# A change to a kernel

A Trainium2 kernel in raw Bass. Each change is traced through the code before it is run; then its result is given, and at the end why.

## The inputs

The reference program's inputs, by name, type and shape:

~~~text
L0_attn_x: float32 [8, 512, 512]
L0_attn_w_attn: float32 [512, 1536]
L0_attn_b_attn: float32 [1536]
L0_attn_w_proj: float32 [512, 512]
L0_attn_b_proj: float32 [512]
L0_ffn_w_fc: float32 [2048, 512]
L0_ffn_w_proj: float32 [512, 2048]
~~~

## The kernel

This version passes the check below. Parts that the changes do not touch are left out, as marked.

~~~python
import numpy as np
from contextlib import ExitStack
import concourse.bass as bass
from concourse import mybir
BATCHES, T, E, HEADS = 8, 512, 512, 16
HD = E // HEADS
F = 4 * E
PARTS = 128
TB = T // PARTS
EC = E // PARTS
FC = F // PARTS
VW = 2 * HD + 1
THETA = 10000.0
W_UP = 16.0
S_UP = W_UP * W_UP
# ... lines 16 to 18 left out
ATTN_SCALE = float(E) ** -0.5
PROJ_K = ATTN_SCALE / S_UP
P_UP = 1.0 / (PROJ_K * BIAS_UP)
EPS_LN, EPS_BIT = 1e-5, 1e-6
NEG = -1.0e30
# ... lines 24 to 38 stand in the diff
    for u in range(FC):
        uses += [("up", u)] if prev else []
# ... lines 41 to 54 left out
N_SETUP = len(general_plan(False, True, True, True))
# ... lines 56 to 61 stand in the diff
    if isinstance(j, int) and j == BATCHES:
        return N_FIRST + N_SETUP + N_USUAL * (BATCHES - 2) + N_NO_NEXT
# ... lines 64 to 68 left out
def need(eng, semaphore, count):
    if not isinstance(count, int) or count > 0:
        eng.wait_ge(semaphore, count)
def build(nc, x, w_attn, b_attn, w_proj, b_proj, w_fc, w_down, rope, out):
# ... lines 73 to 76 left out
    HI, LO = 0, 1
    x_v = x.rearrange("(r p) e -> p r e", p=PARTS)
    out_v = out.rearrange("(r p) e -> r p e", p=PARTS)
    with ExitStack() as ctx:
        def sb(name, shape, dt):
            return ctx.enter_context(nc.sbuf_tensor(name, shape, dt))
        def sem(name):
            return ctx.enter_context(nc.semaphore(name))
# ... lines 85 to 88 left out
        c_sum = sb("c_sum", [PARTS, E], f32)
# ... lines 90 to 100 left out
        mhalf = sb("mhalf", [PARTS, TB], f32)
        qk = sb("qk", [PARTS, 2, HEADS, T], f16)
# ... lines 103 to 107 left out
        xo = sb("xo", [PARTS, TB, E], f32)
# ... lines 109 to 115 stand in the diff
        r_sum = sb("r_sum", [PARTS, TB], f32)
        mx = sb("mx", [PARTS, PARTS], f32)
        m_f = sb("m_f", [HEADS * TB, PARTS], f32)
        m_half = sb("m_half", [HEADS * TB, 2, PARTS], f16)
        bn = sb("bn", [PARTS, 4, TB, 6], f32)
# ... lines 121 to 124 left out
        shift = sb("shift", [PARTS, 4, TB], f32)
        h_negm = sb("h_negm", [PARTS, TB], f32)
# ... lines 127 to 132 stand in the diff
        theta = sb("theta", [PARTS, 2, 2], f32)
        g_sq = sb("g_sq", [PARTS, 2], f32)
        c_fin = sb("c_fin", [PARTS, 1], f32)
        LX, LP, L1, LF = range(4)
# ... lines 137 to 146 left out
        rot2 = temp[:, 2048:4096].rearrange("p (r n) -> p r n", r=2)
# ... lines 148 to 154 stand in the diff
        score = [ctx.enter_context(nc.psum_tensor(f"score{i}", [PARTS, 512], f32)) for i in range(3)]
# ... lines 156 to 158 left out
        SQ_STEPS = 3 * FC
        H_SUM, H_SQ = 264, 268
        x_in, xres_in = sem("x_in"), sem("xres_in")
        wv_in, wp_in, rope_in, rows_in = sem("wv_in"), sem("wp_in"), sem("rope_in"), sem("rows_in")
        wqk_in = [sem(f"wqk_in{c}") for c in range(EC)]
# ... lines 164 to 170 stand in the diff
            sem(n) for n in ("wv_hi", "wp_hi", "rot_cross", "rot_step", "rot_done", "wqk_hi"))
        w_low, w_ready, bias_step, bias_cols = (sem(n) for n in ("w_low", "w_ready", "bias_step", "bias_cols"))
        g_sums, g_step, g_total, tern_half, tern_ready, sign_full, sign_drained = (
            sem(n) for n in ("g_sums", "g_step", "g_total", "tern_half", "tern_ready", "sign_full", "sign_drained"))
        c_full, c_ready = sem("c_full"), sem("c_ready")
        g_full, g_drained = sem("g_full"), sem("g_drained")
        s_full, s_drained = sem("s_full"), sem("s_drained")
        pv_full, pv_drained = sem("pv_full"), sem("pv_drained")
        down_full, down_drained = sem("down_full"), sem("down_drained")
# ... lines 180 to 185 stand in the diff
            sem(n) for n in ("m_neg", "m_hi", "o_sums", "o_recip", "o_ready", "x1_ready"))
        bn_done = [sem(f"bn_done{i}") for i in range(4)]
        mv_done = [sem(f"mv_done{i}") for i in range(4)]
        ln_terms = [sem(f"ln_terms{i}") for i in range(4)]
        h_step, h_terms = sem("h_step"), sem("h_terms")
        ln_pow = [sem(f"ln_pow{i}") for i in range(4)]
        ln_ready = [sem(f"ln_ready{i}") for i in range(4)]
        sq_step, out_ready = sem("sq_step"), sem("out_ready")
# ... lines 194 to 214 left out
        def _(sp):
# ... lines 216 to 225 left out
            sp.dma_start(b_row, b_attn[:, 0:2 * E]).then_inc(rows_in, 16)
            sp.dma_start(x1[:, :, :], w_proj.rearrange("(c p) n -> p c n", p=PARTS)).then_inc(wp_in, 16)
            sp.wait_ge(w_low, 2 + EC)
# ... lines 229 to 233 left out
            sp.wait_ge(w_ready, 2)
            sp.dma_start(qk[96:98, 1, :, :], t16[96:98, 0, :].unsqueeze(1).to_broadcast([2, HEADS, T])
# ... lines 236 to 266 stand in the diff
                        src = qkn[HD * i:HD * (i + 1), g % 2, :, :]
                        head = qk[:, :, 4 * g + i, :]
# ... lines 269 to 276 stand in the diff
                            sp.wait_ge(down_full, TB * j)
                        if setup:
                            sp.wait_ge(tern_ready, 2 * FC)
                        row = TB * j if isinstance(j, int) else sp.snap(TB * j)
                        sp.dma_start(xres, x_v[:, bass.ds(row, TB), :]).then_inc(xres_in, 16)
# ... lines 282 to 293 stand in the diff
            pe.wait_ge(ident_copy, 3)
# ... lines 295 to 300 left out
            def gamma_total(m):
                pe.wait_ge(g_step, 5 * m + 1)
                if m:
                    pe.wait_ge(sign_drained, FC)
                nc.tensor.matmul(down[:, m:m + 1], ones32[:, :], gt[:, m:m + 1], start=True, stop=True
                                 ).then_inc(g_total, 1)
            def sign_turn(n):
# ... lines 308 to 312 left out
                                             t16[:, n % 2, PARTS * c:PARTS * (c + 1)], ident16[:, :])
# ... lines 314 to 328 stand in the diff
                    return mm
# ... lines 330 to 338 left out
                def hidden_sums(u):
                    drained("up", u)
                    for half in (HI, LO):
                        for tb in range(TB):
                            first, final = u == 0 and half == HI, u == FC - 1 and half == LO
                            mm = nc.tensor.matmul(pv[:, H_SUM + tb:H_SUM + tb + 1],
                                                  hT[:, half, u, PARTS * tb:PARTS * (tb + 1)], ones16[:, 0:1],
                                                  start=first and tb == 0, stop=final, skip_group_check=True)
# ... lines 347 to 353 stand in the diff
                    mm.then_inc(hsq_full, 1)
                def ffn_down(tb, part):
                    if part == 0:
                        need(pe, down_drained, TB * (j - 1) + tb)
                    for u in range(4 * part, 4 * part + 4):
                        for half in (HI, LO):
                            mm = nc.tensor.matmul(down[:, :], hT[:, half, u, PARTS * tb:PARTS * (tb + 1)], t2T[:, u, :],
# ... lines 361 to 371 stand in the diff
                            mm = nc.tensor.matmul(bank[:, at:at + n], qk[0:96, 0, u, PARTS * tb:PARTS * (tb + 1)],
                                                  qk[0:96, 1, u, 0:n], start=(at == 0), stop=True,
                                                  skip_group_check=True)
                            at += n
                        mm.then_inc(s_full, 1)
                def scores(h):
                    def part(bank, at, s, t0, t1, start):
                        return nc.tensor.matmul(bank[:, at:at + t1 - t0], qk[0:98, 1, h, PARTS * s:PARTS * (s + 1)],
                                                qk[0:98, 0, h, t0:t1], start=start, stop=True, skip_group_check=True)
# ... lines 381 to 402 stand in the diff
                            for half in (HI, LO):
# ... lines 404 to 407 left out
                    mm.then_inc(pv_full, 1)
                def x_turn(tb):
                    pe.wait_ge(xn_ready, TB * (j + 1) + tb + 1)
                    bank = claim("xT", tb)
                    turn(bank, lambda c: xn[:, tb % 2, PARTS * c:PARTS * (c + 1)]).then_inc(g_full, 1)
# ... lines 413 to 441 left out
                def x2_turn(tb):
                    pe.wait_ge(xn2_ready, TB * j + tb + 1)
                    bank = claim("x2T", tb)
                    turn(bank, lambda c: xn[:, tb % 2, PARTS * c:PARTS * (c + 1)]).then_inc(g_full, 1)
# ... lines 446 to 467 stand in the diff
                    hidden_sums(FC - 2)
                    hidden_sums(FC - 1)
                if here:
                    scores(0)
# ... lines 472 to 477 stand in the diff
                        values(tb)
                    bias_columns()
                    pe.wait_ge(w_low, 2 + EC)
                for h in range(HEADS):
                    if nxt and h in QK_AT:
                        queries_keys(*QK_AT[h])
                    if setup and h == W2_FROM - 1:
# ... lines 485 to 533 stand in the diff
                    for u in range(FC):
                        mm = nc.tensor.matmul(down[:, :], ones16[:, :], t2T[:, u, :], start=(u == 0), stop=(u == FC - 1))
# ... lines 536 to 538 left out
        def _(act):
            def high(out, in_, bias=None, scale=1.0):
                if bias is None:
                    return nc.scalar.activation(out, in_, ACT.Copy, scale=scale)
# ... lines 543 to 548 stand in the diff
                    return gen[general_bank(j, k)]
                def blocks(bank, n=PARTS):
                    return bank[:, :].rearrange("p (c t) -> p c t", t=n)
# ... lines 552 to 558 stand in the diff
                def x_turned(tb):
                    high(xT[:, HI, :, PARTS * tb:PARTS * (tb + 1)], blocks(filled("xT", tb))).then_inc(xT_hi, 1)
                def values(tb):
                    bank = filled("v", tb)
                    if here and tb == 0:
                        act.wait_ge(pv_full, HEADS * (j + 1))
                    high(v_sb[:, tb, :, 0:HD], blocks(bank, HD)).then_inc(v_hi, 1)
                def queries_keys(g, which):
# ... lines 567 to 569 left out
                    if which == 0:
                        need(act, stacked[(g - 2) % 4], 192 * (j + 1 + (1 if g >= 2 else 0)))
                    high(qkn[:, g % 2, 1 + which, :], bank[:, :], bias=qk_bias[:, EC * which + g:EC * which + g + 1]
# ... lines 573 to 586 stand in the diff
                def copy_y(tb):
# ... lines 588 to 590 left out
                def residual(tb):
                    if tb == 0:
                        act.wait_ge(xres_in, 16 * (j + 1))
                    act.wait_ge(ln_ready[LP], TB * j + tb + 1)
# ... lines 595 to 600 stand in the diff
                def x2_turned(tb):
                    high(x2T[:, HI, :, PARTS * tb:PARTS * (tb + 1)], blocks(filled("x2T", tb))).then_inc(x2T_hi, 1)
# ... lines 603 to 623 left out
                for u in range(FC):
                    if prev:
# ... lines 626 to 636 stand in the diff
                                     ).then_inc(wv_hi, 1)
                        x_turned(X_AT[u])
# ... lines 639 to 642 left out
                if nxt and not here:
                    for c in range(EC):
                        act.wait_ge(rot_done, c + 1)
                        high(wa[:, HI, c, 0:2 * E], rot1[:, c % 2, :], scale=W_UP).then_inc(wqk_hi, 1)
# ... lines 647 to 693 left out
        def _(dve):
# ... lines 695 to 730 left out
            def biases():
                dve.wait_ge(bias_step, 3)
                dve.wait_ge(rot_cross, 2 * EC + 2)
                V.tensor_tensor(b_r1, b_r1, b_r2, ALU.add).then_inc(bias_step, 1)
                dve.wait_ge(bias_cols, 1)
                V.tensor_scalar(qk_bias[:, :], down[:, 0:2 * EC], W_UP, None, ALU.mult).then_inc(w_ready, 1)
            def projection_weights():
                dve.wait_ge(wp_hi, 1)
                for c in range(EC):
                    last_op = V.scalar_tensor_tensor(out=wp[:, LO, c, :], in0=x1[:, c, :], scalar=W_UP,
                                                     in1=wp[:, HI, c, :], op0=ALU.mult, op1=ALU.subtract)
# ... lines 742 to 747 stand in the diff
                    return bank[:, :].rearrange("p (c t) -> p c t", t=n)
                def thresholds(m):
# ... lines 750 to 753 left out
                    s0 = 1 + 5 * m
# ... lines 755 to 763 left out
                    if m == 1:
# ... lines 765 to 767 left out
                        dve.wait_ge(g_step, s0 + 6)
# ... lines 769 to 775 left out
                                           op1=ALU.subtract).then_inc(tern_ready, 1)
# ... lines 777 to 783 stand in the diff
                            n = PARTS * (tb + 1)
                            part = score[i][:, at:at + n]
                            op = V.tensor_tensor_reduce(part, part, mask_rows[:, T - n:T], 1.0, -3.0e38, ALU.add,
                                                        ALU.max, mx[:, TB * u + tb:TB * u + tb + 1])
                            at += n
                        op.then_inc(s_drained, 1)
                def halve_maxima():
                    bank = bank_of("shift", 0)
                    dve.wait_ge(g_full, g0 + G["shift", 0] + 1)
                    V.tensor_scalar(m_f[:, :], bank[0:HEADS * TB, 0:PARTS], -1.0 / ROW_UP, P_LIFT * S_UP / ROW_UP,
                                    ALU.mult, ALU.add).then_inc(m_neg, 1)
                    dve.wait_ge(m_neg, j + 1)
                    V.tensor_copy(m_half[:, HI, :], m_f[:, :]).then_inc(m_hi, 1)
                    dve.wait_ge(m_hi, j + 1)
                    low(m_half[:, LO, :], m_f[:, :], m_half[:, HI, :]).then_inc(g_drained, 1)
                def moments(ln, tb):
# ... lines 800 to 823 stand in the diff
                    V.scalar_tensor_tensor(out=h_var[:, :], in0=pv[:, H_SQ:H_SQ + TB], scalar=1.0 / F,
                                           in1=h_msq[:, :], op0=ALU.mult, op1=ALU.subtract).then_inc(h_step, 1)
                    dve.wait_ge(h_step, 3 * (j - 1) + 3)
                    V.tensor_scalar(e_fin[:, :], h_var[:, :], EPS_BIT, c_fin[:, 0:1], ALU.add, ALU.mult
                                    ).then_inc(h_terms, 1)
# ... lines 829 to 839 stand in the diff
                    n = TB * (j - 1) + tb
                    if tb == 0:
                        dve.wait_ge(h_terms, j)
                    dve.wait_ge(mv_done[LF], n + 1)
                    V.tensor_tensor(veps[:, LF, tb:tb + 1], mv[:, LF, tb, 1:2], e_fin[:, tb:tb + 1], ALU.add
                                    ).then_inc(ln_terms[LF], 1)
# ... lines 846 to 855 left out
                    V.scalar_tensor_tensor(out=qkn[:, g % 2, 3 * which, :], in0=bank_of("qk", (g, which))[:, :],
                                           scalar=qk_bias[:, EC * which + g:EC * which + g + 1],
                                           in1=qkn[:, g % 2, 1 + which, :], op0=ALU.add, op1=ALU.subtract
                                           ).then_inc(g_drained, 1)
# ... lines 860 to 879 left out
                def o_low(tb):
                    dve.wait_ge(oT_hi, TB * j + tb + 1)
                    low(oT[:, tb % 2, LO, :, :], blocks(bank_of("oT", tb)), oT[:, tb % 2, HI, :, :]
                        ).then_inc(g_drained, 1)
                def y_moments(tb):
                    n = TB * j + tb
                    dve.wait_ge(y_copied, n + 1)
                    V.bn_stats(bn[:, LP, tb, :], bank_of("proj", tb)[:, :]).then_inc(g_drained, 1)
# ... lines 888 to 894 stand in the diff
                    V.scalar_tensor_tensor(out=x1[:, tb, :], in0=y_sb[:, tb % 2, :], scalar=rstd[:, LP, tb:tb + 1],
                                           in1=xres[:, tb, :], op0=ALU.mult, op1=ALU.add).then_inc(x1_ready, 1)
                    dve.wait_ge(x1_ready, n + 1)
                    V.bn_stats(bn[:, L1, tb, :], x1[:, tb, :]).then_inc(bn_done[L1], 1)
# ... lines 899 to 911 stand in the diff
                    ternary(0)
# ... lines 913 to 927 stand in the diff
                    if nxt and u in X_AT:
                        x_low(X_AT[u])
                    if setup and u + 2 < FC:
# ... lines 931 to 937 stand in the diff
                    value_weights()
# ... lines 939 to 951 left out
                for h in range(HEADS):
                    if nxt and h in QK_AT:
                        qk_low(*QK_AT[h])
                    if setup and h == W2_FROM - 1:
# ... lines 956 to 968 stand in the diff
                    for u in w2_chunks(setup, h):
                        if u + 2 < FC:
                            ternary(FC + u + 2)
# ... lines 972 to 1025 stand in the diff
            run(dve, iteration)
        @block.gpsimd
        def _(pool):
            P = nc.gpsimd
# ... lines 1030 to 1052 left out
            def crossed(out, w, n):
# ... lines 1054 to 1056 left out
                for k in range(2):
                    sin = s2[:, :, k].unsqueeze(1).to_broadcast([n, 2, E // 2])
                    P.tensor_tensor(o2[:, :, :, k], w2[:, :, :, 1 - k], sin, ALU.mult).then_inc(rot_cross, 1)
            def crossed_weights():
# ... lines 1061 to 1065 left out
                    crossed(rot2[:, c % 2, :], wa_in[:, c, 0:2 * E], PARTS)
                pool.wait_ge(rows_in, 80)
# ... lines 1068 to 1073 stand in the diff
                    P.tensor_tensor(rstd[:, ln, tbs], veps[:, ln, tbs], mhalf[:, 0:width], ALU.pow
                                    ).then_inc(ln_pow[ln], 1)
                    pool.wait_ge(ln_pow[ln], n)
                    P.tensor_tensor(shift[:, ln, tbs], negm[:, ln, tbs], rstd[:, ln, tbs], ALU.mult
                                    ).then_inc(ln_ready[ln], 1)
                def power1(ln, b, tb):
# ... lines 1080 to 1085 stand in the diff
                        pool.wait_ge(sq_step, n)
                    whole = acc_add if u else acc
                    P.tensor_tensor(whole[:, :], hT[:, HI, u, :], hT[:, LO, u, :], ALU.add).then_inc(sq_step, 1)
                    pool.wait_ge(sq_step, n + 1)
                    P.tensor_tensor(whole[:, :], whole[:, :], whole[:, :], ALU.mult).then_inc(sq_step, 1 if u else 2)
                    if u:
                        pool.wait_ge(sq_step, n + 2)
                        P.tensor_tensor(acc[:, :], acc[:, :], acc_add[:, :], ALU.add).then_inc(sq_step, 1)
# ... lines 1094 to 1100 left out
                                    ALU.is_lt).then_inc(tern_half, 1)
# ... lines 1102 to 1114 stand in the diff
                if setup:
# ... lines 1116 to 1156 left out
~~~

## The check

Each version is built for the chip and then run in the instruction-level simulator with its race detector on. The run must end, and the outputs must be finite and agree with the reference within bounds. A version can fail by a data race, a semaphore race, a deadlock, NaN or inf, wrong values, a read of memory that it has not written, or a refusal by the build. The simulator fills memory that was never written with NaN and refuses most reads of bytes that still belong to an earlier tile.

## Change 1, to the kernel above

~~~diff
--- before.py
+++ after.py
@@ -24,15 +24,17 @@
 QK_AT = {1: (0, 0), 2: (0, 1), 3: (1, 0), 4: (1, 1), 7: (2, 0), 8: (2, 1), 11: (3, 0), 12: (3, 1)}
 DOWN_AT = {0: [(1, 0)], 5: [(1, 1), (1, 2)], 6: [(1, 3)], 9: [(2, 0), (2, 1)], 10: [(2, 2), (2, 3)],
            13: [(3, 0), (3, 1)], 14: [(3, 2), (3, 3)]}
-FINAL_AT = {8: 1, 12: 2, 15: 3}
+FINAL_AT = {7: 1, 11: 2, 15: 3}
 SQUARES_AT = 6
-FINISH_AT = {6: 0, 9: 1, 13: 2}
+FINISH_AT = {6: 0, 8: 1, 12: 2}
 W2_FROM = 5
-EARLY = 7
-MAX_AT = {0: 7, 1: 8, 3: 9, 4: 10, 6: 11, 7: 12, 9: 13, 10: 14, 12: 15}
-SHIFT_AT = 14
-X_AT = {8: 0, 10: 1, 12: 2, 14: 3}
-X_NORM_AT = 4
+STEP_MAX = {9: 0, 10: 1, 13: 2, 14: 3}
+LATE_MAX = (4, 5, 6)
+EARLY = len(STEP_MAX) + len(LATE_MAX)
+MAX_AT = {0: 7, 2: 8, 4: 9, 6: 10, 8: 11, 9: 12, 10: 13, 11: 14, 12: 15}
+SHIFT_AT = 13
+X_AT = {7: 0, 9: 1, 11: 2, 14: 3}
+X_NORM_AT = 5
 CONSTS = 13
 def general_plan(prev, here, nxt, setup):
     uses = []
@@ -56,6 +58,18 @@
 N_USUAL = len(general_plan(True, True, True, False))
 N_NO_NEXT = len(general_plan(True, True, False, False))
 AFTER_O = N_USUAL - 1 - general_plan(True, True, True, False)["oT", 3]
+def score_plan(here, nxt):
+    uses = [("max", h) for h in range(EARLY, HEADS)] + [("scores", 0)] if here else []
+    for h in range(HEADS):
+        if nxt and here and h in STEP_MAX:
+            uses.append(("next max", STEP_MAX[h]))
+        if here and h + 1 < HEADS:
+            uses.append(("scores", h + 1))
+    if nxt:
+        uses += [("next max", h) for h in (LATE_MAX if here else range(EARLY))]
+    return {use: 3 * k for k, use in enumerate(uses)}
+def score_base(j):
+    return 0 if isinstance(j, int) and j < 0 else 6 * HEADS * j + 3 * EARLY
 def general_base(j):
     if isinstance(j, int) and j <= 0:
         return 0 if j < 0 else N_FIRST
@@ -109,7 +123,6 @@
         xn = sb("xn", [PARTS, 2, E], f32)
         x1 = sb("x1", [PARTS, TB, E], f32)
         probs = sb("probs", [PARTS, 2, 2, 1280], f16)
-        z = sb("z", [PARTS, E], f32)
         acc = sb("acc", [PARTS, T], f32)
         acc_add = sb("acc_add", [PARTS, T], f32)
         oA = sb("oA", [PARTS, TB, HD], f32)
@@ -127,6 +140,7 @@
         h_msq = sb("h_msq", [PARTS, TB], f32)
         h_var = sb("h_var", [PARTS, TB], f32)
         e_fin = sb("e_fin", [PARTS, TB], f32)
+        spare = sb("spare", [PARTS, 1], f32)
         gs = sb("gs", [PARTS, 2 * EC], f32)
         gt = sb("gt", [PARTS, 2], f32)
         gam = sb("gam", [PARTS, 2], f32)
@@ -148,7 +162,7 @@
         b_row, b_r1, b_r2 = (temp[0:1, 4096 + 1024 * i:5120 + 1024 * i] for i in range(3))
         vb_in, pb_in = temp[:, 7168:7680], temp[:, 7680:8192]
         rope_sb = probs[:, 0, :, :].rearrange("p a n -> p (a n)").bitcast(f32)[:, 0:2 * E]
-        m_stage = z[:, 0:PARTS]
+        m_stage = acc[:, 0:PARTS]
         t16 = acc_add[:, :].bitcast(f16).rearrange("p (r e) -> p r e", r=2)
         below = acc[:, :].bitcast(f16).rearrange("p (r e) -> p r e", r=2)
         x2T_junk = x2T[:, 0, :, :].rearrange("p c t -> p (c t)")
@@ -164,7 +178,7 @@
         wfc_in, wdown_in = ([sem(f"{n}{i}") for i in range(PIECES)] for n in ("wfc_in", "wdown_in"))
         stacked = [sem(f"stacked{g}") for g in range(4)]
         shift_rows = sem("shift_rows")
-        stored = sem("stored")
+        stored = [sem(f"stored{i}") for i in range(2)]
         consts, rows_zero, ident_copy, k_rows = (
             sem(n) for n in ("consts", "rows_zero", "ident_copy", "k_rows"))
         wv_hi, wp_hi, rot_cross, rot_step, rot_done, wqk_hi = (
@@ -180,6 +194,7 @@
         hsum_full, hsq_full = sem("hsum_full"), sem("hsq_full")
         xn_ready, xT_hi, v_hi, qk_hi, h_full, exp_full = (
             sem(n) for n in ("xn_ready", "xT_hi", "v_hi", "qk_hi", "h_full", "exp_full"))
+        gelu_done = sem("gelu_done")
         oT_hi, y_copied, xb_ready, xn2_ready, x2T_hi, fin_ready = (
             sem(n) for n in ("oT_hi", "y_copied", "xb_ready", "xn2_ready", "x2T_hi", "fin_ready"))
         m_neg, m_hi, o_sums, o_recip, o_ready, x1_ready = (
@@ -236,31 +251,32 @@
                          ).then_inc(k_rows, 16)
             def iteration(j, prev, here, nxt, setup):
                 G, g0 = general_plan(prev, here, nxt, setup), general_base(j)
+                S, s0 = score_plan(here, nxt), score_base(j)
                 if nxt and here:
                     row = TB * (j + 1) if isinstance(j, int) else sp.snap(TB * (j + 1))
                     need(sp, xn_ready, TB * (j + 1))
                     if not setup:
                         sp.wait_ge(g_full, g0 - AFTER_O)
                     sp.dma_start(xo[:, :, :], x_v[:, bass.ds(row, TB), :]).then_inc(x_in, 16)
+                if here:
+                    sp.wait_ge(g_drained, g0 + G["shift", 0] + 1)
+                    for half in (HI, LO):
+                        sp.dma_start(qk[96 + half:97 + half, 0, :, :].rearrange("o h (b t) -> o (h b) t", b=TB),
+                                     m_half[:, half, :]).then_inc(shift_rows, 16)
                 if setup:
                     sp.wait_ge(tern_ready, FC)
                     for i in range(PIECES):
                         sp.dma_start(stage[:, len_piece * i:len_piece * (i + 1)], w_down[PARTS * i:PARTS * (i + 1), :]
                                      ).then_inc(wdown_in[i], 16)
-                if here:
-                    sp.wait_ge(g_drained, g0 + G["shift", 0] + 1)
-                    for half in (HI, LO):
-                        sp.dma_start(qk[96 + half:97 + half, 0, :, :].rearrange("o h (b t) -> o (h b) t", b=TB),
-                                     m_half[:, half, :]).then_inc(shift_rows, 16)
                 def store(tb):
                     row = TB * (j - 1) + tb if isinstance(j, int) else sp.snap(TB * (j - 1) + tb)
                     sp.wait_ge(out_ready, TB * (j - 1) + tb + 1)
-                    sp.dma_start(out_v[bass.ds(row, 1), :, :].rearrange("r p e -> p (r e)"), z[:, :]
-                                 ).then_inc(stored, 16)
+                    sp.dma_start(out_v[bass.ds(row, 1), :, :].rearrange("r p e -> p (r e)"), xn[:, tb % 2, :]
+                                 ).then_inc(stored[tb % 2], 16)
                 def stack(g):
                     if here:
                         n = max(4 * g + 3, max(h for h, what in QK_AT.items() if what[0] == g) + 2)
-                        sp.wait_ge(s_full, 96 * j + 48 + 3 * n + 3)
+                        sp.wait_ge(s_full, s0 + S["scores", n] + 3)
                     else:
                         sp.wait_ge(g_drained, g0 + G["qk", (g, 1)] + 1)
                     for i in range(4):
@@ -269,8 +285,6 @@
                         sp.dma_start(head[0:32, :, :], src[:, 1:3, :]).then_inc(stacked[g], 16)
                         sp.dma_start(head[32:64, :, :], src[:, 0:3:2, :]).then_inc(stacked[g], 16)
                         sp.dma_start(head[64:96, :, :], src[:, 1:4:2, :]).then_inc(stacked[g], 16)
-                if prev:
-                    store(0)
                 for g in range(4):
                     if g == 3 and here:
                         if prev:
@@ -282,12 +296,11 @@
                     if nxt:
                         stack(g)
                     if prev:
-                        if g in (0, 1):
-                            store(g + 1)
-                        if g == 3:
-                            store(3)
+                        for tb in ((), (0, 1), (2,), (3,))[g]:
+                            store(tb)
             run(sp, iteration)
-            sp.wait_ge(stored, 16 * TB * BATCHES)
+            for half in stored:
+                sp.wait_ge(half, 16 * 2 * BATCHES)
         @block.tensor
         def _(pe):
             pe.wait_ge(consts, CONSTS)
@@ -314,15 +327,16 @@
                 mm.then_inc(sign_full, 1)
             def iteration(j, prev, here, nxt, setup):
                 G, g0 = general_plan(prev, here, nxt, setup), general_base(j)
+                S, s0 = score_plan(here, nxt), score_base(j)
                 def claim(name, n):
                     k = G[name, n]
                     need(pe, g_drained, g0 + k - 2)
                     return gen[general_bank(j, k)]
                 def drained(name, n):
                     pe.wait_ge(g_drained, g0 + G[name, n] + 1)
-                def claim_score(k):
-                    need(pe, s_drained, 96 * j + k - 2)
-                    return score[k % 3]
+                def claim_score(use, i):
+                    need(pe, s_drained, s0 + S[use] + i - 2)
+                    return score[i]
                 def turn(bank, block, n=EC):
                     for c in range(n):
                         mm = nc.tensor.transpose(bank[:, PARTS * c:PARTS * (c + 1)], block(c), ident32[:, :])
@@ -347,7 +361,7 @@
                     if u == FC - 1:
                         mm.then_inc(hsum_full, 1)
                 def square_sums():
-                    pe.wait_ge(sq_step, SQ_STEPS * j)
+                    pe.wait_ge(sq_step, SQ_STEPS * j if here else SQ_STEPS * (j - 1) + FC - 1)
                     for tb in range(TB):
                         mm = nc.tensor.matmul(pv[:, H_SQ + tb:H_SQ + tb + 1], acc[:, PARTS * tb:PARTS * (tb + 1)],
                                               ones32[:, 0:1], start=True, stop=True)
@@ -361,11 +375,11 @@
                                                   start=(u == 0 and half == HI), stop=(u == FC - 1 and half == LO))
                     if part == 3:
                         mm.then_inc(down_full, 1)
-                def max_pass(u, ahead):
+                def max_pass(u, ahead=0):
                     if u % 4 == 0:
                         pe.wait_ge(stacked[u // 4], 192 * (j + ahead + 1))
                     for i, tbs in enumerate(((3,), (0, 2), (1,))):
-                        bank = claim_score(96 * ahead + 3 * u + i)
+                        bank = claim_score(("next max" if ahead else "max", u), i)
                         at = 0
                         for tb in tbs:
                             n = PARTS * (tb + 1)
@@ -381,22 +395,22 @@
                     if h == 0:
                         pe.wait_ge(k_rows, 16)
                         pe.wait_ge(shift_rows, 32 * (j + 1))
-                    bank = claim_score(48 + 3 * h)
+                    bank = claim_score(("scores", h), 0)
                     nc.tensor.matmul(bank[:, :].rearrange("p (b t) -> p b t", b=TB), identb[:, :],
                                      mask_b[:, :].unsqueeze(1).to_broadcast([PARTS, TB, PARTS]),
                                      start=True, stop=False, skip_group_check=True)
                     for s in range(TB):
                         mm = part(bank, PARTS * s, s, PARTS * s, PARTS * (s + 1), False)
                     mm.then_inc(s_full, 1)
-                    bank = claim_score(48 + 3 * h + 1)
+                    bank = claim_score(("scores", h), 1)
                     part(bank, 0, 0, PARTS, T, True)
                     part(bank, 384, 2, 3 * PARTS, T, False).then_inc(s_full, 1)
-                    bank = claim_score(48 + 3 * h + 2)
+                    bank = claim_score(("scores", h), 2)
                     part(bank, 0, 1, 2 * PARTS, T, True).then_inc(s_full, 1)
                 def weigh(h):
-                    pe.wait_ge(s_drained, 96 * j + 48 + 3 * h + 3)
+                    pe.wait_ge(s_drained, s0 + S["scores", h] + 3)
                     need(pe, pv_drained, HEADS * j + h)
-                    if prev and h == SQUARES_AT:
+                    if prev and here and h == SQUARES_AT:
                         square_sums()
                     for tb in range(TB):
                         for s in range(tb + 1):
@@ -446,22 +460,22 @@
                 if setup:
                     gamma_total(0)
                 for u in range(FC):
-                    if here and u in MAX_AT:
-                        max_pass(MAX_AT[u], 0)
                     if prev:
                         if u == 0:
                             pe.wait_ge(g_drained, g0)
                         up(u)
+                        if u >= 2:
+                            hidden_sums(u - 2)
+                    if here and u in MAX_AT:
+                        max_pass(MAX_AT[u])
                     if setup:
                         sign_turn(u)
                     if here and u == SHIFT_AT:
-                        pe.wait_ge(s_drained, 96 * j + 48)
+                        pe.wait_ge(s_drained, s0 + S["max", HEADS - 1] + 3)
                         bank = claim("shift", 0)
                         nc.tensor.transpose(bank[:, 0:PARTS], mx[:, :], ident32[:, :]).then_inc(g_full, 1)
                     if nxt and u in X_AT:
                         x_turn(X_AT[u])
-                    if prev and u >= 2:
-                        hidden_sums(u - 2)
                 if prev:
                     ffn_down(0, 0)
                     ffn_down(0, 1)
@@ -472,6 +486,8 @@
                 if prev:
                     ffn_down(0, 2)
                     ffn_down(0, 3)
+                    if not here:
+                        square_sums()
                 if nxt and not here:
                     pe.wait_ge(w_low, 2)
                     for tb in range(TB):
@@ -485,49 +501,47 @@
                         gamma_total(1)
                     for u in w2_chunks(setup, h):
                         sign_turn(FC + u)
-                    if prev:
-                        for tb, part in DOWN_AT.get(h, ()):
-                            ffn_down(tb, part)
+                    pieces = DOWN_AT.get(h, ()) if prev else ()
+                    if h and pieces:
+                        ffn_down(*pieces[0])
+                    if here and nxt and h in STEP_MAX:
+                        max_pass(STEP_MAX[h], 1)
+                    for tb, part in pieces[1:]:
+                        ffn_down(tb, part)
                     if here:
                         if h + 1 < HEADS:
                             scores(h + 1)
                         elif nxt:
                             values(0)
                         weigh(h)
-                    elif prev and h == SQUARES_AT:
-                        square_sums()
+                    if h == 0 and pieces:
+                        ffn_down(*pieces[0])
                 if nxt and not here:
                     for u in range(EARLY):
                         max_pass(u, 1)
                 if here:
                     if nxt:
-                        max_pass(0, 1)
                         values(1)
                     o_turn(0)
-                    if nxt:
-                        max_pass(1, 1)
                     o_turn(1)
+                    if nxt:
+                        max_pass(LATE_MAX[0], 1)
                     project(0)
-                    if nxt:
-                        max_pass(2, 1)
                     o_turn(2)
                     project(1)
                     o_turn(3)
                     project(2)
                     project(3)
                     if nxt:
-                        max_pass(3, 1)
                         values(2)
                     x2_turn(0)
                     if nxt:
-                        max_pass(4, 1)
+                        max_pass(LATE_MAX[1], 1)
                         values(3)
                     x2_turn(1)
-                    if nxt:
-                        max_pass(5, 1)
                     x2_turn(2)
                     if nxt:
-                        max_pass(6, 1)
+                        max_pass(LATE_MAX[2], 1)
                     x2_turn(3)
                 if setup:
                     pe.wait_ge(sign_drained, 2 * FC)
@@ -543,6 +557,7 @@
                 return nc.scalar.activation(out, in_, ACT.Identity, bias=bias, scale=scale)
             def iteration(j, prev, here, nxt, setup):
                 G, g0 = general_plan(prev, here, nxt, setup), general_base(j)
+                S, s0 = score_plan(here, nxt), score_base(j)
                 def filled(name, n):
                     k = G[name, n]
                     act.wait_ge(g_full, g0 + k + 1)
@@ -552,7 +567,14 @@
                 def hidden(u):
                     bank = filled("up", u)
                     nc.scalar.activation(hT[:, HI, u, :], bank[:, :], ACT.Gelu, scale=gam[:, 0:1])
-                    nc.scalar.activation(bank[:, :], bank[:, :], ACT.Gelu, scale=gam[:, 0:1]).then_inc(h_full, 1)
+                    whole = nc.scalar.activation(bank[:, :], bank[:, :], ACT.Gelu, scale=gam[:, 0:1])
+                    if not here:
+                        whole.then_inc(gelu_done, 1)
+                        if u >= 3:
+                            act.wait_ge(sq_step, SQ_STEPS * (j - 1) + u - 2)
+                        act.wait_ge(gelu_done, u + 1)
+                        whole = nc.scalar.activation(xn[:, u % 2, :] if u else acc[:, :], bank[:, :], ACT.Square)
+                    whole.then_inc(h_full, 1)
                 def normalise(tb):
                     nc.scalar.activation(xn[:, tb % 2, :], xo[:, tb, :], ACT.Identity, bias=shift[:, LX, tb:tb + 1],
                                          scale=rstd[:, LX, tb:tb + 1]).then_inc(xn_ready, 1)
@@ -573,14 +595,14 @@
                          ).then_inc(qk_hi, 1)
                 def exponents(h):
                     for i, n in enumerate(SCORE_W):
-                        act.wait_ge(s_full, 96 * j + 48 + 3 * h + i + 1)
+                        act.wait_ge(s_full, s0 + S["scores", h] + i + 1)
                         nc.scalar.activation(probs[:, h % 2, HI, 512 * i:512 * i + n], score[i][:, 0:n], ACT.Exp,
                                              scale=1.0 / S_UP)
                         nc.scalar.activation(score[i][:, 0:n], score[i][:, 0:n], ACT.Exp, scale=1.0 / S_UP
                                              ).then_inc(exp_full, 1)
                 def final(tb):
                     act.wait_ge(ln_ready[LF], TB * (j - 1) + tb + 1)
-                    nc.scalar.activation(z[:, :], z[:, :], ACT.Identity, bias=shift[:, LF, tb:tb + 1],
+                    nc.scalar.activation(xn[:, tb % 2, :], xn[:, tb % 2, :], ACT.Identity, bias=shift[:, LF, tb:tb + 1],
                                          scale=rstd[:, LF, tb:tb + 1]).then_inc(fin_ready, 1)
                 def o_turned(tb):
                     high(oT[:, tb % 2, HI, :, :], blocks(filled("oT", tb))).then_inc(oT_hi, 1)
@@ -595,6 +617,8 @@
                     nc.scalar.activation(xres[:, tb, :], xres[:, tb, :], ACT.Identity, bias=shift[:, LP, tb:tb + 1]
                                          ).then_inc(xb_ready, 1)
                 def normalise2(tb):
+                    if tb < 2 and prev:
+                        act.wait_ge(stored[tb], 16 * 2 * j)
                     act.wait_ge(ln_ready[L1], TB * j + tb + 1)
                     nc.scalar.activation(xn[:, tb % 2, :], x1[:, tb, :], ACT.Identity, bias=shift[:, L1, tb:tb + 1],
                                          scale=rstd[:, L1, tb:tb + 1]).then_inc(xn2_ready, 1)
@@ -626,11 +650,12 @@
                         hidden(u)
                     if setup:
                         sign_turned(u)
+                    if nxt and u == X_NORM_AT:
+                        act.wait_ge(ln_ready[LX], j + 2)
+                        normalise(0)
+                        normalise(1)
                     if nxt and u in X_AT:
                         if X_AT[u] == 0:
-                            act.wait_ge(ln_ready[LX], j + 2)
-                            normalise(0)
-                            normalise(1)
                             if not here:
                                 act.wait_ge(wv_in, 16)
                                 high(wa[:, HI, :, 2 * E:3 * E], wa_in[:, :, 2 * E:3 * E], scale=W_UP
@@ -742,6 +767,7 @@
                 last_op.then_inc(w_ready, 1)
             def iteration(j, prev, here, nxt, setup):
                 G, g0 = general_plan(prev, here, nxt, setup), general_base(j)
+                S, s0 = score_plan(here, nxt), score_base(j)
                 def bank_of(name, n):
                     return gen[general_bank(j, G[name, n])]
                 def blocks(bank, n=PARTS):
@@ -777,7 +803,9 @@
                 def hidden_low(u):
                     dve.wait_ge(h_full, FC * (j - 1) + u + 1)
                     low(hT[:, LO, u, :], bank_of("up", u)[:, :], hT[:, HI, u, :]).then_inc(g_drained, 1)
-                def maxima(u):
+                def maxima(u, ahead=0):
+                    dve.wait_ge(s_full, s0 + S["next max" if ahead else "max", u] + 3)
+                    V.tensor_copy(spare[:, :], mhalf[:, 0:1])
                     for i, tbs in enumerate(((3,), (0, 2), (1,))):
                         at = 0
                         for tb in tbs:
@@ -800,24 +828,27 @@
                     V.tensor_scalar(negm[:, ln, tb:tb + 1], bn[:, ln, tb, 1:2], bn[:, ln, tb, 4:5], -0.5,
                                     ALU.add, ALU.mult)
                     V.bn_aggr(mv[:, ln, tb, :], bn[:, ln, tb, :]).then_inc(mv_done[ln], 1)
-                def terms(ln, tbs, var_ops, n):
+                def terms(ln, tbs, *var_ops):
                     V.tensor_scalar(veps[:, ln, tbs], mv[:, ln, tbs, 1], *var_ops).then_inc(ln_terms[ln], 1)
-                def x_moments():
-                    dve.wait_ge(x_in, 16 * (j + 2))
-                    for tb in range(TB):
-                        V.bn_stats(bn[:, LX, tb, :], xo[:, tb, :]).then_inc(bn_done[LX], 1)
-                    dve.wait_ge(bn_done[LX], TB * (j + 2))
-                    for tb in range(TB):
-                        moments(LX, tb)
-                    dve.wait_ge(mv_done[LX], TB * (j + 2))
-                    terms(LX, slice(0, TB), (EPS_LN, None, ALU.add), 0)
+                def x_moments(tb):
+                    if tb == 0:
+                        dve.wait_ge(x_in, 16 * (j + 2))
+                    V.bn_stats(bn[:, LX, tb, :], xo[:, tb, :]).then_inc(bn_done[LX], 1)
+                    dve.wait_ge(bn_done[LX], TB * (j + 1) + tb + 1)
+                    moments(LX, tb)
+                    if tb == TB - 1:
+                        dve.wait_ge(mv_done[LX], TB * (j + 2))
+                        terms(LX, slice(0, TB), EPS_LN, None, ALU.add)
                 def hidden_mean():
                     dve.wait_ge(hsum_full, j)
+                    if not here:
+                        dve.wait_ge(hsq_full, j)
                     V.tensor_scalar(h_negm[:, :], pv[:, H_SUM:H_SUM + TB], -1.0 / F, None, ALU.mult
                                     ).then_inc(h_step, 1)
                     dve.wait_ge(h_step, 3 * (j - 1) + 1)
                 def hidden_variance():
-                    dve.wait_ge(pv_full, HEADS * j + SQUARES_AT + 1 if here else HEADS * BATCHES)
+                    if here:
+                        dve.wait_ge(pv_full, HEADS * j + SQUARES_AT + 1)
                     dve.wait_ge(hsq_full, j)
                     V.tensor_tensor(h_msq[:, :], h_negm[:, :], h_negm[:, :], ALU.mult).then_inc(h_step, 1)
                     dve.wait_ge(h_step, 3 * (j - 1) + 2)
@@ -829,11 +860,11 @@
                 def final(tb):
                     n = TB * (j - 1) + tb
                     dve.wait_ge(down_full, n + 1)
-                    need(dve, stored, 16 * n)
-                    V.scalar_tensor_tensor(out=z[:, :], in0=c_sum[:, :], scalar=h_negm[:, tb:tb + 1],
+                    need(dve, stored[tb % 2], 16 * (2 * (j - 1) + tb // 2))
+                    V.scalar_tensor_tensor(out=xn[:, tb % 2, :], in0=c_sum[:, :], scalar=h_negm[:, tb:tb + 1],
                                            in1=down[:, :], op0=ALU.mult, op1=ALU.add).then_inc(down_drained, 1)
                     dve.wait_ge(down_drained, n + 1)
-                    V.bn_stats(bn[:, LF, tb, :], z[:, :]).then_inc(bn_done[LF], 1)
+                    V.bn_stats(bn[:, LF, tb, :], xn[:, tb % 2, :]).then_inc(bn_done[LF], 1)
                     dve.wait_ge(bn_done[LF], n + 1)
                     moments(LF, tb)
                 def final_terms(tb):
@@ -888,7 +919,7 @@
                     dve.wait_ge(g_drained, g0 + G["proj", tb] + 1)
                     moments(LP, tb)
                     dve.wait_ge(mv_done[LP], n + 1)
-                    terms(LP, slice(tb, tb + 1), (EPS_LN / PROJ_K ** 2, None, ALU.add), n)
+                    terms(LP, slice(tb, tb + 1), EPS_LN / PROJ_K ** 2, None, ALU.add)
                 def first_sum(tb):
                     n = TB * j + tb
                     dve.wait_ge(xb_ready, n + 1)
@@ -899,13 +930,11 @@
                     dve.wait_ge(bn_done[L1], n + 1)
                     moments(L1, tb)
                     dve.wait_ge(mv_done[L1], n + 1)
-                    terms(L1, slice(tb, tb + 1), (1.0 + EPS_BIT, EPS_LN * EPS_BIT, ALU.mult, ALU.add), n)
+                    terms(L1, slice(tb, tb + 1), 1.0 + EPS_BIT, EPS_LN * EPS_BIT, ALU.mult, ALU.add)
                 def x2_low(tb):
                     dve.wait_ge(x2T_hi, TB * j + tb + 1)
                     cols = slice(PARTS * tb, PARTS * (tb + 1))
                     low(x2T[:, LO, :, cols], blocks(bank_of("x2T", tb)), x2T[:, HI, :, cols]).then_inc(g_drained, 1)
-                def scored(h, b):
-                    dve.wait_ge(s_full, 96 * b + 3 * h + 3)
                 if setup:
                     thresholds(0)
                     dve.wait_ge(k_rows, 16)
@@ -913,15 +942,13 @@
                     ternary(1)
                 for u in range(FC):
                     if here and u in MAX_AT:
-                        scored(MAX_AT[u], j)
+                        maxima(MAX_AT[u])
                     if prev:
                         hidden_low(u)
-                    if here and u in MAX_AT:
-                        maxima(MAX_AT[u])
                     if here and u == SHIFT_AT:
                         halve_maxima()
-                    if nxt and u == X_NORM_AT:
-                        x_moments()
+                    if nxt and u < TB:
+                        x_moments(u)
                     if nxt and not here and u == X_NORM_AT:
                         rotation(0)
                         rotation(1)
@@ -931,7 +958,11 @@
                         ternary(u + 2)
                 if prev:
                     hidden_mean()
+                    if not here:
+                        hidden_variance()
                     final(0)
+                    if not here:
+                        final_terms(0)
                 if here:
                     probs_low(0)
                 if nxt and not here:
@@ -956,13 +987,15 @@
                         thresholds(1)
                         ternary(FC)
                         ternary(FC + 1)
-                    if prev and h == SQUARES_AT:
+                    if prev and here and h == SQUARES_AT:
                         hidden_variance()
                         final_terms(0)
                     if prev and h in FINAL_AT:
                         final(FINAL_AT[h])
                         final_terms(FINAL_AT[h])
                     if here:
+                        if nxt and h in STEP_MAX:
+                            maxima(STEP_MAX[h], 1)
                         head_output(h)
                         if h + 1 < HEADS:
                             probs_low(h + 1)
@@ -972,54 +1005,36 @@
                 if nxt and not here:
                     projection_weights()
                     for u in range(EARLY):
-                        scored(u, j + 1)
-                        maxima(u)
+                        maxima(u, 1)
                 if here:
                     if nxt:
                         v_low(0)
-                        scored(0, j + 1)
                         v_low(1)
-                        maxima(0)
                     o_low(0)
-                    if nxt:
-                        scored(1, j + 1)
                     o_low(1)
                     if nxt:
-                        maxima(1)
+                        maxima(LATE_MAX[0], 1)
                     y_moments(0)
-                    if nxt:
-                        scored(2, j + 1)
                     o_low(2)
-                    if nxt:
-                        maxima(2)
                     y_moments(1)
+                    o_low(3)
                     first_sum(0)
-                    o_low(3)
                     y_moments(2)
                     first_sum(1)
                     y_moments(3)
                     first_sum(2)
                     if nxt:
-                        scored(3, j + 1)
                         v_low(2)
-                        maxima(3)
                     first_sum(3)
-                    if nxt:
-                        scored(4, j + 1)
                     x2_low(0)
                     if nxt:
-                        maxima(4)
+                        maxima(LATE_MAX[1], 1)
                         v_low(3)
-                    if nxt:
-                        scored(5, j + 1)
                     x2_low(1)
-                    if nxt:
-                        maxima(5)
-                        scored(6, j + 1)
                     x2_low(2)
-                    if nxt:
-                        maxima(6)
                     x2_low(3)
+                    if nxt:
+                        maxima(LATE_MAX[2], 1)
                 if setup:
                     dve.wait_ge(c_full, 1)
                     V.tensor_copy(c_sum[:, :], down[:, :]).then_inc(c_ready, 1)
@@ -1068,6 +1083,7 @@
                 crossed(b_r2, b_row, 1)
             def iteration(j, prev, here, nxt, setup):
                 G, g0 = general_plan(prev, here, nxt, setup), general_base(j)
+                S, s0 = score_plan(here, nxt), score_base(j)
                 def power(ln, tbs, terms_n, n):
                     pool.wait_ge(ln_terms[ln], terms_n)
                     width = tbs.stop - tbs.start
@@ -1080,6 +1096,13 @@
                     n = TB * b + tb + 1
                     power(ln, slice(tb, tb + 1), n, n)
                 def squares(u):
+                    if not here:
+                        if u:
+                            pool.wait_ge(h_full, FC * (j - 1) + u + 1)
+                            if u >= 2:
+                                pool.wait_ge(sq_step, SQ_STEPS * (j - 1) + u - 1)
+                            P.tensor_tensor(acc[:, :], acc[:, :], xn[:, u % 2, :], ALU.add).then_inc(sq_step, 1)
+                        return
                     pool.wait_ge(g_drained, g0 + G["up", u] + 1)
                     n = SQ_STEPS * (j - 1) + 3 * u
                     if u:
@@ -1102,13 +1125,13 @@
                 def finish(tb):
                     n = TB * (j - 1) + tb
                     pool.wait_ge(fin_ready, n + 1)
-                    P.tensor_tensor(z[:, :], z[:, :], x1[:, tb, :], ALU.add).then_inc(out_ready, 1)
+                    P.tensor_tensor(xn[:, tb % 2, :], xn[:, tb % 2, :], x1[:, tb, :], ALU.add).then_inc(out_ready, 1)
                 for u in range(FC):
                     if prev:
                         squares(u)
                     if setup:
                         under(u)
-                    if nxt and u == (X_NORM_AT + 2 if setup else 2):
+                    if nxt and u == (5 if setup else 2):
                         power(LX, slice(0, TB), j + 2, j + 2)
                 if nxt and not here:
                     crossed_weights()
~~~

### Trace

1. Hunks in order.
   - Constants: `FINAL_AT`, `FINISH_AT`, `MAX_AT`, `SHIFT_AT`, `X_AT` and `X_NORM_AT` move. `STEP_MAX` and `LATE_MAX` are new.
   - `score_plan` and `score_base` number `s_full`/`s_drained`.
   - `z` goes, `spare` comes, and `m_stage` moves to `acc`. `stored` becomes two semaphores and `gelu_done` is added.
   - SP: shift rows before `w_down`; stores from `xn[:, tb % 2]` in a new order.
   - PE: plan-based claims, an earlier `hidden_sums`, look-ahead maxima inside the head loop, and `square_sums` earlier in the last iteration.
   - ACT: `Square` in the last iteration, `final` on `xn`, earlier `normalise`, and a `stored` wait in `normalise2`.
   - DVE: `maxima` with a `spare` copy, `x_moments` per tb, `final` on `xn`, and a new order at the end.
   - Pool: last-iteration additions, `finish` on `xn`, and the LX power in setup at u=5.

2. Do the score counts agree?
   - j=-1 has seven "next max" uses, 21 counts, and `score_base(0)` = 21.
   - j=0 has 9 max + 16 scores + 4 step + 3 late = 32 uses, 96 counts, so base(1) = 117.
   - j=7 has 25 uses. j=8 has none.
   - First max at j=0, bank 0: `need` 21+0+0-2 = 19. Counts 1..19 cover head 6's first bank (count 19).
   - Every use starts at a multiple of 3, so `score[i]` equals the old modulo.

3. Do PE and DVE walk that plan in the same order? PE at h=9 runs `max_pass(0,1)`, then `scores(10)`. DVE at h=9 runs `maxima(0,1)`, `head_output(9)`, `probs_low(10)`. The plan lists "next max" before scores h+1, and h=10, 13 and 14 are alike. The late heads 4, 5, 6 follow in order on both. `MAX_AT` ascends 7..15.

4. Can the head loop deadlock?
   - At h=9 PE first runs `ffn_down(2,0)`, which needs `final(1)`, now at DVE h=7. That one needs parts (1,1)..(1,3), issued by PE h=6.
   - `max_pass(0,1)` then needs scores(9) drained, done by DVE at h=8, and `stacked[0]`.
   - `stack(0)` waits for scores(4), issued at h=3.
   - `final(2)` at h=11 needs PE h=10; `final(3)` at 15 needs PE h=14.
   - h=0: `ffn_down(1,0)` follows `weigh(0)`, which waits for `probs_low(0)`, after `final(0)`. No cycle.

5. Does a stack overwrite a head still read? n = 4, 7, 11, 15. Each wait `s0 + S["scores", n] + 3` is PE's last bank of head n, and matmuls complete in order, so heads 4g..4g+3 are finished. Look-ahead heads 0..3 need group 0, and 4..6 need group 1, each guarded by `pe.wait_ge(stacked[u // 4], 192 * (j + ahead + 1))`.

6. First half of an iteration.
   - PE at u: `up(u)`, `hidden_sums(u-2)`, max pass. DVE at u: maxima, then `hidden_low(u)`. PE needs only `hidden_low(u-2)` before the max pass, so DVE's wait at u is met.
   - At u=12 head 15 is reduced. At u=13 PE waits for `S["max", 15] + 3`, which DVE has reached.
   - The shift bank claim reaches three uses back, to xT 2 (u=11), if the unseen plan lines order the uses as PE does.
   - The body of `general_plan` is mostly left out.

7. `spare` and `mhalf`: are they ordered? Successive copies write `spare` on one engine. The second follows a wait on `s_full` for a third bank, which PE could claim only after `s_drained` from the preceding use of that bank. For back-to-back maxima that is a DVE reduction issued after the previous copy. VectorE is strict FIFO and the chain passes through its completion. `mhalf` is a constant; PE waits for `consts` before any `s_full`, though the writer's line is left out. Both operands are SBUF fp32 with 128 partitions.

8. `x_moments(0)` at u=0 waits for `x_in` 16(j+2). The SP load depends on `xn_ready` and the previous oT turns, not on DVE's new iteration. Non-setup Pool reaches the LX power at u=2 and waits for DVE u=3, which needs nothing Pool issues later in the loop. In setup Pool passes `under(4)` and `under(5)` before the power. DVE's `x_moments(3)` follows `ternary(4)`. ACT's wait at u=5 comes after `sign_turned(5)`. The body of `under` is not shown, but its two-deep buffer gives no visible cycle.

9. `xn` as the final buffer, ordinary iteration.
   - Could `final(0)` overwrite an x block PE still reads? The x turns stand at u=7, 9, 11, 14, before `ffn_down(0,*)`. `dve.wait_ge(down_full, n + 1)` closes it for both halves.
   - `final(2)` waits for `stored[0]` at 16(2(j-1)+1), so tb 0 has landed. `final(3)` does so with `stored[1]`.
   - `normalise2(0/1)` waits for 32j, all four stores of this iteration. The next `normalise(0)` at u=5 comes after ACT's `x2_turned`, so PE has read.
   - DVE writes, ACT scales after `ln_ready[LF]`, Pool adds after `fin_ready`, and SP reads after `out_ready`.

10. Is `stored[i]` a semaphore race? Stores 0 and 2 share one semaphore, but the data for store 2 exists only after the wait for store 0, and the next store 0 needs the wait for both. At most one DMA per semaphore is in flight. The end wait 16·2·8 = 256 matches two stores per batch.

11. Does the store order stall? SP runs `stack(1)`, `store(0)`, `store(1)`, `stack(2)`, `store(2)`, then g=3. `store(0)` needs Pool's `finish(0)`, which follows ACT's `final(0)` at h=6, and `store(1)` needs `finish(1)`, which follows ACT's `final(1)` at h=8. `final(2)` at h=11 needs `store(0)`. `normalise2(1)` needs `store(3)`, thus `finish(3)`, which precedes LP work if Pool keeps it straight after the loop; that placement is left out.

12. Last iteration, j=8, `sq_step` base 48·7 = 336.
   - u=0: ACT squares into `acc`. u=1: into `xn[:,1]`; Pool waits for `h_full` 112+2 and adds, 337. u=2: Pool waits for 337.
   - ACT u=3 waits for 336+1, so `xn[:,1]` is free. u=15 waits for 349, and Pool ends at 351 = 336+15, exactly what `square_sums` awaits.
   - `gelu_done` counts u+1, covering the read of the in-place Gelu.
   - Before u=1, `xn` held x2 of j=7; `filled("up",1)` puts PE's later work behind those reads.
   - DVE drains the bank only after `h_full`, now posted by Square.

13. Does `final(0)` at j=8 race with Pool's xn reads, or pv reads with PE? `square_sums` follows all 15 additions, and `hidden_mean` waits for `hsq_full` before touching pv or xn. H_SUM's data survives `start=True`, which the Trainium skill's PSUM page says clears bits, not data. PE then runs `ffn_down(1,0)` after `final(0)`; no cycle.

14. `m_stage` in `acc` against `below` in `acc`: `under` writes at j=0 only, after a whole j=-1 iteration. The reader of `m_stage` is in left-out lines. `t16`, in `acc_add`, keeps its `k_rows` wait.

15. Tail order: DVE takes oT0, oT1, proj0, oT2, proj1, oT3, as PE does. x2T0, v3, x2T1..3 match too. `w_down` after the shift rows delays pieces only; `ternary(FC)` comes at h=4, and the shift wait needs DVE u=13.

16. Weighing: no fault was found in the printed lines. The riskiest new access is `final` writing `xn`, closed by `down_full` on one side and by `act.wait_ge(stored[tb], 16 * 2 * j)` on the other. The remaining doubt lies in the unseen uses of `m_stage` and the unseen ACT and Pool ordering. The forecast is a pass.

Verdict before the run: it passes the check (chance of passing: 76 in 100).

### Result

The version passed the check.

## Why change 1 passed

A near version failed with a semaphore race:

~~~text
SemaphoreRace: DVE (I-9000) waits for semaphore $123 stored >= 16, which can be met by SP (I-222) (incremented it to 16) and also by SP (I-224) (incremented it to 32): on hardware the wait may pass after either.
~~~

From that version to this one:

~~~diff
--- before.py
+++ after.py
@@ -179,5 +179,5 @@
         stacked = [sem(f"stacked{g}") for g in range(4)]
         shift_rows = sem("shift_rows")
-        stored = sem("stored")
+        stored = [sem(f"stored{i}") for i in range(2)]
         consts, rows_zero, ident_copy, k_rows = (
             sem(n) for n in ("consts", "rows_zero", "ident_copy", "k_rows"))
@@ -273,5 +273,5 @@
                     sp.wait_ge(out_ready, TB * (j - 1) + tb + 1)
                     sp.dma_start(out_v[bass.ds(row, 1), :, :].rearrange("r p e -> p (r e)"), xn[:, tb % 2, :]
-                                 ).then_inc(stored, 16)
+                                 ).then_inc(stored[tb % 2], 16)
                 def stack(g):
                     if here:
@@ -300,5 +300,6 @@
                             store(tb)
             run(sp, iteration)
-            sp.wait_ge(stored, 16 * TB * BATCHES)
+            for half in stored:
+                sp.wait_ge(half, 16 * 2 * BATCHES)
         @block.tensor
         def _(pe):
@@ -617,6 +618,6 @@
                                          ).then_inc(xb_ready, 1)
                 def normalise2(tb):
-                    if tb == 0 and prev:
-                        act.wait_ge(stored, 16 * TB * j)
+                    if tb < 2 and prev:
+                        act.wait_ge(stored[tb], 16 * 2 * j)
                     act.wait_ge(ln_ready[L1], TB * j + tb + 1)
                     nc.scalar.activation(xn[:, tb % 2, :], x1[:, tb, :], ACT.Identity, bias=shift[:, L1, tb:tb + 1],
@@ -860,5 +861,5 @@
                     n = TB * (j - 1) + tb
                     dve.wait_ge(down_full, n + 1)
-                    need(dve, stored, 16 * (n - 1))
+                    need(dve, stored[tb % 2], 16 * (2 * (j - 1) + tb // 2))
                     V.scalar_tensor_tensor(out=xn[:, tb % 2, :], in0=c_sum[:, :], scalar=h_negm[:, tb:tb + 1],
                                            in1=down[:, :], op0=ALU.mult, op1=ALU.add).then_inc(down_drained, 1)
~~~

The easiest place to break was the count on the output stores. `final(tb)` writes `xn[:, tb % 2, :]`, so `final(2)` must wait for store 0 of the batch. Store 1 may be in flight too, since SP issues `store(0)` and `store(1)` with no wait on a store between them.

In the near version both raised one semaphore and DVE waited for `16 * (n - 1)`. For n = 2 that is 16. The message says either of SP's increments (I-222 to 16, I-224 to 32) can meet `stored >= 16`. They are likely stores 0 and 1 of the first batch. The deciding rule, that such a wait is refused, comes from the message. The DMA skill page gives the chip's ground: two DMAs in flight that share one semaphore can fill the count before the first has landed, so each in-flight slot needs its own.

Here `.then_inc(stored[tb % 2], 16)` splits the count by half of `xn`, and `need(dve, stored[tb % 2], 16 * (2 * (j - 1) + tb // 2))` gives 16 on `stored[0]` for `final(2)` in the first batch. Store 2 carries data that exists only after that wait, so only store 0 can meet it. The chip itself was not run.

The trace in hindsight. The forecast was right. Step 10 decided it: it found at most one store in flight per semaphore, with the two end counts at 16·2·8 = 256. Step 9 gave the matching waits for `final(2)` and `final(3)`. Recounted: the score bases 21 and 117, the first claim at 19, and the last iteration's 336, 337, 349 and 351. Steps 6, 8, 11 and 14 leaned on left-out lines (the general plan, `under`, Pool's placement of `finish(3)`, the user of `m_stage`). The pass settles those doubts for the simulator only.

To carry over. When one output buffer becomes two halves whose stores can be in flight together, check whether a wait for the older store can be met by the newer one's increment. A separate semaphore per half, with each next store on it ordered behind that wait, rules this out.
